# A change to a kernel

A Trainium2 kernel in raw Bass. Each change is traced through the code before it is run; then its result is given, and at the end why.

## The inputs

From the reference program:

~~~python
kernel_name = 'mk_decoder_postln_d1_seqx_r4_9ef18f'
~~~

The reference program's inputs, by name, type and shape:

~~~text
x: float32 [16, 128, 256]
ctx_1024: float32 [16, 128, 256]
L0_attn_wq_lin: float32 [256, 256]
L0_attn_bq_lin: float32 [256]
L0_attn_wk_lin: float32 [256, 256]
L0_attn_bk_lin: float32 [256]
L0_attn_wv_lin: float32 [256, 256]
L0_attn_bv_lin: float32 [256]
L0_attn_wq_loc: float32 [256, 256]
L0_attn_bq_loc: float32 [256]
L0_attn_wk_loc: float32 [256, 256]
L0_attn_bk_loc: float32 [256]
L0_attn_wv_loc: float32 [256, 256]
L0_attn_bv_loc: float32 [256]
L0_attn_wo: float32 [256, 256]
L0_attn_bo: float32 [256]
L0_attn_wg1: float32 [768, 256]
L0_attn_bg1: float32 [256]
L0_attn_wg2: float32 [256, 256]
L0_attn_bg2: float32 [256]
L0_attn_rel_bias: float32 [129, 16]
L0_attn_ln_g: float32 [256]
L0_attn_ln_b: float32 [256]
L0_xattn_Wq: float32 [256, 256]
L0_xattn_Wk: float32 [256, 256]
L0_xattn_Wv: float32 [256, 256]
L0_xattn_Wo: float32 [256, 256]
L0_ffn_router_weight: float32 [32, 256]
L0_ffn_router_bias: float32 [32]
L0_ffn_gate_w: float32 [32, 128, 256]
L0_ffn_up_w: float32 [32, 128, 256]
L0_ffn_down_w: float32 [32, 256, 128]
L0_ffn_shared_gate_w: float32 [256, 256]
L0_ffn_shared_up_w: float32 [256, 256]
L0_ffn_shared_down_w: float32 [256, 256]
~~~

## The kernel

This version passes the check below. Parts that the changes do not touch are left out, as marked.

~~~python
from contextlib import ExitStack
import concourse.bass as bass
import numpy as np
from concourse import mybir
F32 = mybir.dt.float32
F16 = mybir.dt.float16
ALU = mybir.AluOpType
ACT = mybir.ActivationFunctionType
AX_X = mybir.AxisListType.X
U32 = mybir.dt.uint32
P = 128
D = 256
KT = D // P
NB = 16
# ... lines 15 to 20 left out
NE = 32
NGRP = 4
EG = NE // NGRP
TOPK = 4
EI = 128
# ... lines 26 to 28 left out
NT = NB * TOPK + NE
CAP = NB * P + P
BLOCKS = CAP // P
NDEST = NB * P * TOPK
RW = D + 2
# ... lines 34 to 56 left out
def wait(eng, sem, value):
    if not isinstance(value, int) or value > 0:
        eng.wait_ge(sem, value)
def live(n, count=NB):
    return 0 <= n < count
# ... lines 62 to 67 left out
    def wait(self, pe, use, n):
        i = n + self.lags[use]
        for order in self.orders:
            k = order.index(use) if use in order else 0
            while use in order and i + k // len(order) >= 0:
                k -= 1
                prev = order[k % len(order)]
                tile = i + k // len(order) - self.lags[prev]
                if 0 <= tile < NB:
                    pe.wait_ge(self.emptied[prev], self.reads.get(prev, 1) * (tile + 1))
                    break
def decoder_kernel(nc, x, ctx_t, wcat, vecs, rowvecs, rel_bias, consts, masks, experts, rbias_d, out):
    es = ExitStack()
    with es:
        def sb(name, shape, dt=F32, st=es):
            return st.enter_context(nc.sbuf_tensor(name, shape, dt))
# ... lines 84 to 87 left out
        banks = [es.enter_context(nc.psum_tensor(f"bank{i}", [P, 512], F32)) for i in range(8)]
# ... lines 89 to 107 left out
        x_rows = nc.dram_tensor("x_rows", ((NE * BLOCKS + 1) * P, RW), U32, kind="Internal").ap()
# ... lines 109 to 112 left out
        with ExitStack() as st:
# ... lines 114 to 120 left out
            rows = s1("rows", [P, 4 * D])
# ... lines 122 to 209 left out
            with nc.Block() as block:
                @block.sync
                def _(sp):
                    sp.dma_start(xs[:, 0:4, :], x_tiles[:, 0:4, :]).then_inc(x_in[0], 16)
                    sp.dma_start(ident[:], consts[:, 0:P]).then_inc(const_in, 16)
                    sp.dma_start(vec[:], vecs).then_inc(const_in, 16)
                    sp.dma_start(par[:], masks).then_inc(const_in, 16)
                    sp.dma_start(rows[:], rowvecs.rearrange("(a n) -> a n", a=1).broadcast_to([P, 4 * D])
                                 ).then_inc(const_in, 16)
                    sp.wait_ge(pad_set, 3)
                    sp.dma_start(x_rows[NE * CAP:NE * CAP + P, :], padrow[:]).then_inc(padded, 16)
                    for c, (t, col, width) in enumerate(W_PIECES):
                        wait_split(sp, c - WB)
                        sp.dma_start(wst[:, c % WB, :, 0:width], w_tiles[:, :, t * W1COLS + col:t * W1COLS + col + width]).then_inc(w_in[c % WB], 16)
                        if c == 3:
                            sp.dma_start(rel[:].rearrange("p g h k -> p (g h k)"), rel_bias).then_inc(rel_in, 16)
                        if c in (1, 2, 5):
                            k = {1: 1, 2: 2, 5: 3}[c]
                            sp.dma_start(xs[:, 4 * k:4 * k + 4, :], x_tiles[:, 4 * k:4 * k + 4, :]).then_inc(x_in[k], 16)
                @block.gpsimd
                def _(pool):
# ... lines 231 to 255 left out
                    def hTlo(n):
                        if live(n):
                            pool.wait_ge(hThi_ready, n + 1)
                            pool.tensor_tensor(hT[:, n, 1], hTf[:, n % 2], hT[:, n, 0], ALU.subtract).then_inc(hTlo_ready, 1)
# ... lines 260 to 267 left out
                    def ma(n):
                        if live(n):
# ... lines 270 to 272 left out
                            pool.tensor_tensor(gt[:, s], gt[:, s], ldif[:, s], ALU.mult).then_inc(mixa, 1)
# ... lines 274 to 286 left out
                    def ld(n):
                        if live(n):
# ... lines 289 to 291 left out
                            pool.tensor_tensor(ldif[:, s], lwTf[:, s, 0:2], lwTf[:, s, 2:4], ALU.subtract).then_inc(ldif_r, 1)
                    def lwlo(n):
                        if live(n):
# ... lines 295 to 297 left out
                            pool.tensor_tensor(lwT_lo[:, s], lwTf[:, s], lwT_hi[:, s], ALU.subtract).then_inc(lwlo_r, 1)
                    def mlo(n):
                        if live(n):
# ... lines 301 to 303 left out
                            pool.tensor_tensor(mix_lo[:, s], mix[:, s], mix_hi[:, s], ALU.subtract).then_inc(mixlo_r, 1)
# ... lines 305 to 311 left out
                    def z1lo(n):
                        if live(n):
# ... lines 314 to 316 left out
                            pool.tensor_tensor(z1_lo[:, s], z1f[:, s], z1_hi[:, s], ALU.subtract).then_inc(z1lo_r, 1)
                    def vlo(n):
                        if live(n):
# ... lines 320 to 322 left out
                            pool.tensor_tensor(vloc_lo[:, s, :, 0:HD], vloc[:, s].rearrange("p (h d) -> p h d", h=NH), vloc_hi[:, s, :, 0:HD],
                                               ALU.subtract).then_inc(vlo_r, 1)
                    def kmh(n):
                        if live(n):
# ... lines 327 to 329 left out
                            for b in range(2):
                                pool.tensor_scalar(k_hi[:, s, :, b], kfull[:, s, 0], parq[:, b:b + 1], None, ALU.mult).then_inc(khi_r, 1)
                    def kml(n):
                        if live(n):
# ... lines 334 to 336 left out
                            for b in range(2):
                                pool.tensor_scalar(k_lo[:, s, :, b], kfull[:, s, 1], parq[:, b:b + 1], None, ALU.mult).then_inc(klo_r, 1)
# ... lines 339 to 356 left out
                def _(act):
                    def high_part(c):
                        t, col, width = W_PIECES[c]
                        act.wait_ge(w_in[c % WB], 16 * (c // WB + 1))
                        act.activation(w_parts[0][t][:, :, col:col + width], wst[:, c % WB, :, 0:width], ACT.Copy).then_inc(w_hi_done, 1)
# ... lines 362 to 373 left out
                    def hThi(n):
                        if live(n):
                            act.wait_ge(emptied["T"], n + 1)
                            act.wait_ge(hTf_part, n + 1)
                            act.activation(hT[:, n, 0], hTf[:, n % 2], ACT.Copy).then_inc(hThi_ready, 1)
                    def vhi(n):
                        if live(n):
# ... lines 381 to 383 left out
                            act.activation(vloc_hi[:, s, :, 0:HD], vloc[:, s].rearrange("p (h d) -> p h d", h=NH), ACT.Copy).then_inc(vhi_r, 1)
# ... lines 385 to 404 left out
                    def kvs_(n):
                        if live(n):
                            for k in range(KT):
                                act.wait_ge(filled[f"KV{k}"], n + 1)
                                wait(act, filled["NUM"], n - 1)
                                act.activation(kvs[:, n % 2, k], room[f"KV{k}"][:, 0:D + 1], ACT.Copy).then_inc(emptied[f"KV{k}"], 1)
                    def exps(n, g):
                        if live(n):
                            act.wait_ge(sc_part[g], (GH - 1) * (n + 1))
                            act.wait_ge(sc_rd[g], n + 1)
                            for j in range(GH):
                                done = act.activation(sc[:, g, j], sc[:, g, j], ACT.Exp, bias=mn[:, n % 2, g, j:j + 1], scale=-1.0)
                            done.then_inc(sc_exp[g], 1)
                    def pT_high(n, g):
                        if live(n):
                            act.wait_ge(pT_ps[g], n + 1)
                            wait(act, pv_ps, NG * n + g - 1)
                            act.activation(pT_hi[:, g % 2], pT_bank[g][:].rearrange("p (h k) -> p h k", h=GH), ACT.Copy).then_inc(pThi_r[g], 1)
                    def lwf(n):
                        if live(n):
# ... lines 425 to 428 left out
                            act.activation(lwTf[:, n % 2], room["TT"][:].rearrange("p (h k) -> p h k", h=4), ACT.Copy).then_inc(emptied["TT"], 1)
                    def lwhi(n):
                        if live(n):
                            act.wait_ge(emptied["TT"], n + 1)
                            wait(act, filled["Z1"], n - 1)
                            act.activation(lwT_hi[:, n % 2], lwTf[:, n % 2], ACT.Copy).then_inc(lwhi_r, 1)
# ... lines 435 to 441 left out
                    def z1hi(n):
                        if live(n):
                            act.wait_ge(emptied["Z1"], 2 * (n + 1))
                            wait(act, filled["Z2"], n - 1)
                            act.activation(z1_hi[:, n % 2], z1f[:, n % 2], ACT.Copy).then_inc(z1hi_r, 1)
# ... lines 447 to 453 left out
                    def mhi(n):
                        if live(n):
                            act.wait_ge(mixb, n + 1)
                            wait(act, filled["WO"], n - 1)
                            act.activation(mix_hi[:, n % 2], mix[:, n % 2], ACT.Copy).then_inc(mixhi_r, 1)
# ... lines 459 to 483 left out
                def _(dve):
# ... lines 485 to 493 left out
                    dve.tensor_scalar(halfbg2[:], vec[:, V_BG2:V_BG2 + 2], 0.5, None, ALU.mult).then_inc(halfbg_ready, 1)
                    dve.tensor_scalar(parq[:], par[:], QK_SCALE, None, ALU.mult).then_inc(parq_ready, 1)
                    dve.tensor_scalar(bo2[:, 0], rows[:, 3 * D:4 * D], 1.0, None, ALU.mult).then_inc(bo_ready, 1)
                    dve.wait_ge(bo_ready, 1)
                    dve.tensor_tensor(bo2[:, 1], rows[:, 3 * D:4 * D], bo2[:, 0], ALU.subtract).then_inc(bo_ready, 1)
# ... lines 499 to 509 left out
                    def xn_(n):
                        if live(n):
# ... lines 512 to 514 left out
                            dve.tensor_scalar(xn[:, s], xs[:, n], mv[:, s, 0:1], rstd[:, s], ALU.subtract, ALU.mult).then_inc(xn_ready, 1)
                    def kqa(n):
                        if live(n):
                            dve.wait_ge(filled["PJ1"], n + 1)
                            wait(dve, filled["NUM"], n - 1)
                            dve.tensor_tensor(kq[:, n % 2, 0:D], room["PJ1"][:, 0:D], rows[:, 0:D], ALU.add).then_inc(emptied["PJ1"], 1)
                    def vlin_(n):
                        if live(n):
                            dve.wait_ge(filled["PJ1"], n + 1)
                            wait(dve, filled["KV1"], n - 1)
                            dve.tensor_tensor(vlin[:, n % 2, 0:D], room["PJ1"][:, D:2 * D], rows[:, D:2 * D], ALU.add).then_inc(emptied["PJ1"], 1)
                    def vloc_(n):
                        if live(n):
                            dve.wait_ge(filled["PJ2"], n + 1)
                            wait(dve, vlo_r, n - 1)
                            dve.tensor_tensor(vloc[:, n % 2], room["PJ2"][:, 0:D], rows[:, 2 * D:3 * D], ALU.add).then_inc(emptied["PJ2"], 1)
# ... lines 531 to 542 left out
                    def qlo(n):
                        if live(n):
# ... lines 545 to 547 left out
                            for k in range(KT):
                                dve.scalar_tensor_tensor(q_lo[:, s, k], room["PJ4"][:, k * P:(k + 1) * P], vec[:, V_BQLOC + k:V_BQLOC + k + 1],
                                                         q_hi[:, s, k], ALU.add, ALU.subtract).then_inc(emptied["PJ4"], 1)
                    def kfl(n):
                        if live(n):
# ... lines 553 to 555 left out
                            for k in range(KT):
                                dve.scalar_tensor_tensor(kfull[:, s, 1, k], room["PJ5"][:, k * P:(k + 1) * P], vec[:, V_BKLOC + k:V_BKLOC + k + 1],
                                                         kfull[:, s, 0, k], ALU.add, ALU.subtract).then_inc(emptied["PJ5"], 1)
# ... lines 559 to 568 left out
                    def p_low(n, g):
                        if live(n):
                            dve.wait_ge(pThi_r[g], n + 1)
                            wait(dve, pv_ps, NG * n + g - 1)
                            dve.tensor_tensor(pT_lo[:, g % 2], pT_bank[g][:].rearrange("p (h k) -> p h k", h=GH), pT_hi[:, g % 2],
                                              ALU.subtract).then_inc(pT_rd[g], 1)
# ... lines 575 to 579 left out
                    def lw1(n):
                        if live(n):
# ... lines 582 to 584 left out
                            dve.tensor_tensor(lw[:, s, 1].rearrange("p (h d) -> p h d", h=NH), o_heads[:, :, 0:HD],
                                              rsum[:, s].unsqueeze(2).to_broadcast([P, NH, HD]), ALU.mult).then_inc(pv_rd, 1)
                    def lw0(n):
                        if live(n):
# ... lines 589 to 597 left out
                            dve.tensor_scalar(lw[:, s, 0], room["NUM"][:, 0:D], rden[:, s], None, ALU.mult).then_inc(emptied["NUM"], 1)
                    def yt_(n):
                        if live(n):
# ... lines 601 to 603 left out
                            dve.scalar_tensor_tensor(yt[:, s], xs[:, n], 4.0, room["WO"][:, 0:D], ALU.mult, ALU.add).then_inc(emptied["WO"], 1)
# ... lines 605 to 613 left out
                    def x1(n):
                        if live(n):
                            s = n % 2
                            dve.wait_ge(ln2_rstd, n + 1)
                            dve.tensor_scalar(xs[:, n], yt[:, s], mv2[:, s, 0:1], rstd2[:, s], ALU.subtract, ALU.mult).then_inc(x1_ready, 1)
# ... lines 619 to 643 left out
                def _(pe):
# ... lines 645 to 648 left out
                    def scores(n, g):
                        if live(n):
# ... lines 651 to 656 left out
                            for m in range(KT):
                                for t, (qq, kk) in enumerate(((q_hi, k_hi), (q_hi, k_lo), (q_lo, k_hi))):
                                    for j in (g, g + 1):
                                        r = slice(32 * j, 32 * j + 32)
                                        done = pe.matmul(sc_bank[j][:, m * 2 * P:(m + 1) * 2 * P], qq[r, s, m],
                                                         kk[r, s, m].rearrange("p b t -> p (b t)"), start=t == 0, stop=t == 2)
                                        if m == KT - 1 and t == 2:
                                            done.then_inc(sc_ps[j], 1)
# ... lines 665 to 740 left out
                    def gate1(n):
                        if live(n):
# ... lines 743 to 747 left out
                            for m in range(KT):
                                t = 0
                                for w, hp in ((w_hi, 0), (w_lo, 0), (w_hi, 1)):
                                    for k in range(6):
                                        part = (lwT_hi, lwT_lo)[hp][:, s, k] if k < 4 else hT[:, n, hp, k - 4]
# ... lines 753 to 809 left out
        c.sem, c.banks, c.x_rows, c.y_rows = sem, banks, x_rows, y_rows
# ... lines 811 to 827 left out
def chain(eng, sem, per, n):
    done = [0]
    def link(instruction):
        done[0] += 1
        instruction.then_inc(sem, 1)
        eng.wait_ge(sem, per * n + done[0])
# ... lines 834 to 837 left out
def cross_attention(nc, c, ctx_t, experts, consts, rbias_d, out):
    sem, banks, xs, w_hi, w_lo, ident, par, neghalf = c.sem, c.banks, c.xs, c.w_hi, c.w_lo, c.ident, c.par, c.neghalf
    ctx_tiles = ctx_t.rearrange("(k p) (b t) -> p k b t", p=P, t=P)
    shared = c
    with ExitStack() as st:
        def s2(name, shape, dt=F32):
            return st.enter_context(nc.sbuf_tensor(name, shape, dt))
# ... lines 845 to 944 left out
        with nc.Block() as block:
            @block.sync
            def _(sp):
                sp.dma_start(shared.tri[:], consts[:, P:2 * P]).then_inc(rc_in, 16)
                sp.dma_start(shared.first[:], consts[:, 2 * P:2 * P + NE]).then_inc(rc_in, 16)
                sp.dma_start(dest_f[:].rearrange("p n k -> p (n k)"), consts[:, 2 * P + 2 * NE + 1:]).then_inc(rc_in, 16)
                sp.dma_start(shared.rbias[:], rbias_d.rearrange("(a n) -> a n", a=1).broadcast_to([P, NE])).then_inc(rc_in, 16)
                def context(n):
                    if live(n):
                        wait(sp, clo_r, n - 1)
                        sp.dma_start(cst[:, n % 2], ctx_tiles[:, :, n]).then_inc(ctx_in[n % 2], 16)
                def expert(n, k):
                    if live(n):
                        wait(sp, we_lo_done[k], len(PIECES[k]) * n)
                        sp.dma_start(east[:, k], experts[:, n, k]).then_inc(we_in[k], 16)
                def spread_rows(n):
                    if live(n):
                        q = n % RR
                        sp.wait_ge(xhl_lo, n + 1)
                        wait(sp, shared.scattered[q], 16 * TOPK * (n // RR))
                        sp.dma_start(rows4[:, q, :, 0:D], xhl[:, n % 4].bitcast(U32).rearrange("p s d -> p (s d)").unsqueeze(1).to_broadcast([P, TOPK, D])
# ... lines 966 to 972 left out
            def _(pool):
# ... lines 974 to 976 left out
                def c_low(n):
                    if live(n):
# ... lines 979 to 981 left out
                        pool.tensor_tensor(c_lo[:, n % 2], cst[:, n % 2], c_hi[:, n % 2], ALU.subtract).then_inc(clo_r, 1)
                def x1_low(n):
                    if live(n):
                        pool.wait_ge(x1hi_r, n + 1)
                        pool.tensor_tensor(x1[:, n % 2, 1], xs[:, n], x1[:, n % 2, 0], ALU.subtract).then_inc(x1lo_r, 1)
                def we_low(n, k):
                    if live(n):
                        for j, piece in enumerate(PIECES[k]):
                            pool.wait_ge(we_hi_done[k], len(PIECES[k]) * n + j + 1)
                            pool.tensor_tensor(pair(shared.we_lo, piece, n), arrived(piece), pair(shared.we_hi, piece, n), ALU.subtract
                                               ).then_inc(we_lo_done[k], 1)
                def ao_low(n):
                    if live(n):
                        pool.wait_ge(aohi_r, n + 1)
                        pool.tensor_tensor(aox[:, n % 2, 1], ao[:, n % 2], aox[:, n % 2, 0], ALU.subtract).then_inc(aolo_r, 1)
# ... lines 997 to 1004 left out
                def xhl_low(n):
                    if live(n):
                        pool.wait_ge(xhl_hi, n + 1)
                        pool.tensor_tensor(xhl[:, n % 4, 1], xs[:, n], xhl[:, n % 4, 0], ALU.subtract).then_inc(xhl_lo, 1)
                def scatter(n, k):
                    if live(n):
# ... lines 1011 to 1015 left out
                        pool.indirect_dma_start(shared.x_rows, bass.IndirectOffsetOnAxis(ap=slot_ix[:, n, k:k + 1], axis=0),
# ... lines 1017 to 1030 left out
            def _(act):
                act.activation(shared.ident16[:], ident[:], ACT.Copy).then_inc(id16_r, 1)
                def c_high(n):
                    if live(n):
# ... lines 1035 to 1037 left out
                        act.activation(c_hi[:, n % 2], cst[:, n % 2], ACT.Copy).then_inc(chi_r, 1)
                def x1_high(n):
                    if live(n):
                        wait(act, filled["XT"], n - 1)
                        act.activation(x1[:, n % 2, 0], xs[:, n], ACT.Copy).then_inc(x1hi_r, 1)
                def x1T_(n):
                    if live(n):
                        act.wait_ge(filled["XT"], n + 1)
                        wait(act, filled["XPQ"], n - 1)
                        act.activation(x1T[:, n % 2], flipped("XT"), ACT.Copy).then_inc(emptied["XT"], 1)
                def we_high(n, k):
                    if live(n):
                        act.wait_ge(we_in[k], 16 * (n + 1))
                        for piece in PIECES[k]:
                            act.activation(pair(shared.we_hi, piece, n), arrived(piece), ACT.Copy).then_inc(we_hi_done[k], 1)
                def xk_high(n):
                    if live(n):
                        act.wait_ge(filled["XPK"], n + 1)
                        wait(act, xsc_ps[NG - 1], n - 1)
                        for b in range(2):
                            act.activation(xk_hi[:, n % 2, :, b], features("XPK"), ACT.Copy, scale=par[:, b:b + 1]).then_inc(xkhi_r, 1)
                def xq_high(n):
                    if live(n):
                        act.wait_ge(filled["XPQ"], n + 1)
                        wait(act, xsc_ps[NG - 1], n - 1)
                        act.activation(xq_hi[:, n % 2], features("XPQ"), ACT.Copy, scale=-QK_SCALE).then_inc(xqhi_r, 1)
                def xv_high(n):
                    if live(n):
                        act.wait_ge(filled["XPV"], n + 1)
                        wait(act, xpv_ps, NG * (n - 1))
                        act.activation(xv_hi[:, n % 2, :, 0:HD], of_heads("XPV"), ACT.Copy).then_inc(xvhi_r, 1)
                def exps(n, g):
                    if live(n):
                        act.wait_ge(xmn_r[g], n + 1)
                        wait(act, xpT_ps[g], n)
                        for j in range(GH):
                            done = act.activation(scx[:, g, j], sc_bank[g][:, j * P:(j + 1) * P], ACT.Exp, bias=mnx[:, n % 2, g, j:j + 1],
                                                  scale=-1.0)
                        done.then_inc(xsc_exp[g], 1)
                def pT_high(n, g):
                    if live(n):
                        act.wait_ge(xpT_ps[g], n + 1)
                        wait(act, xpv_ps, NG * n + g - 1)
                        act.activation(pTx_hi[:, g % 2], pT_bank[g][:].rearrange("p (h k) -> p h k", h=GH), ACT.Copy).then_inc(xpThi_r[g], 1)
                def ao_high(n):
                    if live(n):
                        act.wait_ge(xpv_rd, n + 1)
                        wait(act, filled["XT2"], n - 1)
                        act.activation(aox[:, n % 2, 0], ao[:, n % 2], ACT.Copy).then_inc(aohi_r, 1)
                def aT_(n):
                    if live(n):
                        act.wait_ge(filled["XT2"], n + 1)
                        wait(act, filled["XWO"], n - 1)
                        act.activation(aT[:, n % 2], flipped("XT2"), ACT.Copy).then_inc(emptied["XT2"], 1)
                def xhl_high(n):
                    if live(n):
# ... lines 1094 to 1096 left out
                        act.activation(xhl[:, n % 4, 0], xs[:, n], ACT.Copy).then_inc(xhl_hi, 1)
                def x2T_(n):
                    if live(n):
                        act.wait_ge(filled["TX"], n + 1)
                        act.activation(shared.xT[:, n], flipped("TX"), ACT.Copy).then_inc(emptied["TX"], 1)
# ... lines 1102 to 1129 left out
            def _(dve):
# ... lines 1131 to 1139 left out
                def p_low(n, g):
                    if live(n):
                        dve.wait_ge(xpThi_r[g], n + 1)
                        wait(dve, xpv_ps, NG * n + g - 1)
                        dve.tensor_tensor(pTx_lo[:, g % 2], pT_bank[g][:].rearrange("p (h k) -> p h k", h=GH), pTx_hi[:, g % 2],
                                          ALU.subtract).then_inc(xpT_rd[g], 1)
                def xk_low(n):
                    if live(n):
                        wait(dve, xsc_ps[NG - 1], n - 1)
                        dve.wait_ge(xkhi_r, 2 * (n + 1))
                        for b in range(2):
                            dve.scalar_tensor_tensor(xk_lo[:, n % 2, :, b], features("XPK"), par[:, b:b + 1], xk_hi[:, n % 2, :, b],
                                                     ALU.mult, ALU.subtract).then_inc(emptied["XPK"], 1)
                def xq_low(n):
                    if live(n):
                        dve.wait_ge(xqhi_r, n + 1)
                        dve.scalar_tensor_tensor(xq_lo[:, n % 2], features("XPQ"), -QK_SCALE, xq_hi[:, n % 2], ALU.mult, ALU.subtract
                                                 ).then_inc(emptied["XPQ"], 1)
                def xv_low(n):
                    if live(n):
                        dve.wait_ge(xvhi_r, n + 1)
                        dve.tensor_tensor(xv_lo[:, n % 2, :, 0:HD], of_heads("XPV"), xv_hi[:, n % 2, :, 0:HD], ALU.subtract).then_inc(emptied["XPV"], 1)
# ... lines 1162 to 1166 left out
                def ao_(n):
                    if live(n):
                        dve.wait_ge(xpv_rec, n + 1)
                        wait(dve, aolo_r, n - 1)
                        dve.tensor_tensor(ao[:, n % 2].rearrange("p (h d) -> p h d", h=NH), o_heads[:, :, 0:HD],
                                          rsx[:, n % 2].unsqueeze(2).to_broadcast([P, NH, HD]), ALU.mult).then_inc(xpv_rd, 1)
# ... lines 1173 to 1181 left out
                def x2(n):
                    if live(n):
                        s = n % 2
                        dve.wait_ge(xln_rstd, n + 1)
                        dve.tensor_scalar(xs[:, n], room["XWO"][:, 0:D], xmv[:, s, 0:1], xrstd[:, s], ALU.subtract, ALU.mult).then_inc(x2_ready, 1)
# ... lines 1187 to 1204 left out
                def picks(n):
                    if live(n):
# ... lines 1207 to 1211 left out
                        link(dve.tensor_tensor(cand[:, s, 0:NE].rearrange("p (g e) -> p g e", g=NGRP),
                                               sfc[:, s].rearrange("p (g e) -> p g e", g=NGRP),
                                               gmask[:, s].unsqueeze(2).to_broadcast([P, NGRP, EG]), ALU.mult))
# ... lines 1215 to 1223 left out
                def weights(n):
                    if live(n):
                        s = n % 2
                        link = chain(dve, weight_step, WEIGHT_STEPS, n)
                        link(dve.scalar_tensor_tensor(wraw[:, s], cout[:, s, 0:NE], TAKEN, score[:, s], ALU.is_equal, ALU.mult,
# ... lines 1229 to 1231 left out
                        link(dve.tensor_scalar(wt[:, s], wraw[:, s], winv[:, s], ROUTE_SCALE, ALU.mult, ALU.mult))
                def places(n):
                    if live(n):
# ... lines 1235 to 1239 left out
                        link(dve.tensor_tensor(ykey[:, s], slots[:, s], selc[:, s], ALU.mult))
# ... lines 1241 to 1249 left out
                def payload(n):
                    if live(n):
# ... lines 1252 to 1255 left out
                        link(dve.tensor_tensor(wpick[:, s], wpick[:, s], wt[:, s].unsqueeze(1).to_broadcast([P, TOPK, NE]), ALU.mult))
# ... lines 1257 to 1282 left out
            def _(pe):
# ... lines 1284 to 1286 left out
                W = (w_hi, w_lo)
                C = (c_hi, c_lo)
                def products(u, lhs, rhs, tiles, width, first=True):
                    for m in range(tiles):
                        t = 0
                        for x_, y_ in ((0, 0), (0, 1), (1, 0)):
                            for k in range(KT):
                                last = pe.matmul(room[u][:, m * width:(m + 1) * width], lhs(x_, k, m), rhs(y_, k, m),
                                                 start=first and t == 0, stop=t == 5)
                                t += 1
                    last.then_inc(filled[u], 1)
                def flip(u, source):
                    for part in range(2):
                        for k in range(KT):
                            last = pe.transpose(flipped(u)[:, part, k], source[:, part, k * P:(k + 1) * P], shared.ident16[:])
# ... lines 1302 to 1307 left out
                def q_proj(n):
                    if live(n):
                        wait_turn(pe, "XPQ", n)
                        pe.wait_ge(emptied["XT"], n + 1)
                        products("XPQ", lambda s, k, m: W[s][:, k, C_XQ + m * P:C_XQ + (m + 1) * P], lambda s, k, m: x1T[:, n % 2, s, k], KT, P)
                def k_proj(n):
                    if live(n):
                        wait_turn(pe, "XPK", n)
                        pe.wait_ge(clo_r, n + 1)
                        products("XPK", lambda s, k, m: W[s][:, k, C_XK + m * P:C_XK + (m + 1) * P], lambda s, k, m: C[s][:, n % 2, k], KT, P)
                def v_proj(n):
                    if live(n):
                        wait_turn(pe, "XPV", n)
                        pe.wait_ge(clo_r, n + 1)
                        products("XPV", lambda s, k, m: C[s][:, n % 2, k], lambda s, k, m: W[s][:, k, C_XV:C_XV + D], 1, D)
                def scores(n, g):
                    if live(n):
# ... lines 1325 to 1329 left out
                        for m in range(KT):
                            for t, (qq, kk) in enumerate(((xq_hi, xk_hi), (xq_hi, xk_lo), (xq_lo, xk_hi))):
                                for j in (g, g + 1):
                                    r = slice(32 * j, 32 * j + 32)
                                    done = pe.matmul(sc_bank[j][:, m * 2 * P:(m + 1) * 2 * P], qq[r, s, m],
                                                     kk[r, s, m].rearrange("p b t -> p (b t)"), start=t == 0, stop=t == 2)
                                    if m == KT - 1 and t == 2:
                                        done.then_inc(xsc_ps[j], 1)
# ... lines 1338 to 1361 left out
                def out_proj(n):
                    if live(n):
# ... lines 1364 to 1366 left out
                        products("XWO", lambda s, k, m: aT[:, n % 2, s, k], lambda s, k, m: W[s][:, k, C_XO:C_XO + D], 1, D, first=False)
# ... lines 1368 to 1400 left out
                    weighted(i - 4, 3)
                    transposed(i - 3, 1)
                    x1_T(i)
                    transposed(i - 3, 0)
                    k_proj(i - 2)
                    transposed(i - 3, 2)
                    q_proj(i - 1)
                    weighted(i - 3, 0)
def expert_layer(nc, c, consts, out):
    sem, banks, xs, W, ident, neghalf = c.sem, c.banks, c.xs, (c.w_hi, c.w_lo), c.ident, c.neghalf
    E = (c.we_hi, c.we_lo)
# ... lines 1412 to 1422 stand in the diff
            return st.enter_context(nc.sbuf_tensor(name, shape, dt))
        known = s3("known", [P, 1 + NE])
        place = known[:, 0:1]
        thr = s3("thr", [P, NB - 1])
        over = s3("over", [P, NE, NB - 1])
        PADC = NE // 2
        cnt = s3("cnt", [P, NE])
        ntile = s3("ntile", [P, NE])
        cums = s3("cums", [P, 2, PADC + NE])
        after = s3("after", [P, NE])
        taken = s3("taken", [P, NE])
        used = s3("used", [P, 1])
        block = s3("block", [P, 1])
        owner = s3("owner", [P, 1])
        diag = s3("diag", [P, 2, P])
        tile_e = s3("tile_e", [P, P], U32)
        tile_row = s3("tile_row", [P, P], U32)
        fill_row = s3("fill_row", [P, NE], U32)
        xg = s3("xg", [P, G, RW], U32)
        yo = s3("yo", [P, YO, D])
        with ExitStack() as before_tail:
            def s3t(name, shape, dt=F32):
                return before_tail.enter_context(nc.sbuf_tensor(name, shape, dt))
            sgate = s3t("sgate", [P, 2, KT, CW])
            shid = s3t("shid", [P, 2, KT, CW])
            sh_hi = s3t("sh_hi", [P, 2, KT, CW], F16)
            sh_lo = s3t("sh_lo", [P, 2, KT, CW], F16)
            gT = s3t("gT", [P, U, 2, KT, P], F16)
            eg = s3t("eg", [P, U, EI])
            eh = s3t("eh", [P, U, EI])
            eh_hi = s3t("eh_hi", [P, U, EI], F16)
            eh_lo = s3t("eh_lo", [P, U, EI], F16)
        yg = s3("yg", [P, YS, TOPK * D])
        ypair = s3("ypair", [P, 2, 2 * D])
        yquad = s3("yquad", [P, 2, D])
        ysum = s3("ysum", [P, 4, D])
        fin = s3("fin", [P, 4, D])
        fstats = s3("fstats", [P, 2, 6])
        fmv = s3("fmv", [P, 4, 2])
        fvar = s3("fvar", [P, 2, 1])
        frstd = s3("frstd", [P, 2, 1])
        k_in = sem("k_in")
        pads = sem("pads")
        fill_r, filled = sem("fill_r"), sem("filled")
        tab_step, tab_ps, tab_ready = sem("tab_step"), sem("tab_ps"), sem("tab_ready")
        sg_ps, su_ps, sd_ps = sem("sg_ps"), sem("su_ps"), sem("sd_ps")
        sg_r, shid_r, shhi_r, shlo_r, sacc_r = sem("sg_r"), sem("shid_r"), sem("shhi_r"), sem("shlo_r"), sem("sacc_r")
        gathered = [sem(f"gathered{k}") for k in range(G)]
        gt_ps, gt_r = sem("gt_ps"), sem("gt_r")
        gu_ps, eg_r, eh_r, ehhi_r, ehlo_r = sem("gu_ps"), sem("eg_r"), sem("eh_r"), sem("ehhi_r"), sem("ehlo_r")
        dn_ps, yo_r = sem("dn_ps"), sem("yo_r")
        stored = [sem(f"stored{k}") for k in range(YO)]
        y_in = [sem(f"y_in{k}") for k in range(YS)]
        pair_r, quad_r, ysum_r = sem("pair_r"), sem("quad_r"), sem("ysum_r")
# ... lines 1477 to 1485 stand in the diff
            @block_.sync
            def _(sp):
                sp.dma_start(known[:], consts[:, 2 * P + NE:2 * P + 2 * NE + 1]).then_inc(k_in, 16)
                sp.wait_ge(fill_r, 1)
                for half_ in range(2):
                    _, rows = nc.values_load_multi_w_load_instructions(
                        fill_row[0:1, half_ * NE // 2:(half_ + 1) * NE // 2], engines=[mybir.EngineType.SP], min_val=0, max_val=NE * CAP - P,
                        skip_runtime_bounds_check_because="an expert's rows start at a multiple of CAP and are at most CAP - P")
                    for v in rows:
                        sp.dma_start(c.x_rows[bass.ds(v, P), :], c.padrow[:]).then_inc(filled, 16)
                for q in range(RR):
                    sp.wait_ge(c.scattered[q], 16 * TOPK * len(range(q, NB, RR)))
                sp.wait_ge(c.padded, 16)
                sp.wait_ge(filled, 16 * NE)
                rows = [e * CAP for e in range(NE)]
# ... lines 1501 to 1514 stand in the diff
                    wait(sp, pair_r, n - YS + 1)
                    sp.dma_start(yg[:, n % YS], c.y_rows[n * P * TOPK:(n + 1) * P * TOPK, :].rearrange("(p k) d -> p (k d)", k=TOPK)
                                 ).then_inc(y_in[n % YS], 16)
                for p in range(4):
                    sp.wait_ge(sent[p], 16 * NB // 4)
            @block_.gpsimd
            def _(pool):
                pool.memset(cums[:, :, 0:PADC], 0.0).then_inc(pads, 1)
                for n in range(NT):
                    pool.wait_ge(yo_r, n + 1)
                    pool.indirect_dma_start(c.y_rows, bass.IndirectOffsetOnAxis(ap=xg_word(U32, n % G, 0), axis=0),
                                            yo[:, n % YO], None, bounds_check=NDEST - 1, oob_is_err=False).then_inc(stored[n % YO], 16)
# ... lines 1527 to 1536 left out
                        pool.tensor_tensor(frstd[:, n % 2], fvar[:, n % 2], neghalf[:], ALU.pow).then_inc(f_rstd, 1)
                unrolled(2, final)
            @block_.scalar
            def _(act):
                def shared_chunk(i, p, h):
                    n = i
                    if live(n, NCH):
                        act.wait_ge(sg_ps, n + 1)
                        wait(act, shid_r, n - 1)
                        act.activation(sgate[:, p], G_BANK[p][:].rearrange("p (m t) -> p m t", m=KT), ACT.Silu).then_inc(sg_r, 1)
                        act.wait_ge(shid_r, n + 1)
                        wait(act, sd_ps, n - 1)
# ... lines 1549 to 1569 stand in the diff
                    act.dma_start(out[n], fin[:, n % 4]).then_inc(sent[n % 4], 16)
            @block_.vector
            def _(dve):
                dve.tensor_scalar(fill_row[:], c.count[:], -1.0, None, ALU.add).then_inc(fill_r, 1)
                link = chain(dve, tab_step, TAB_STEPS, 0)
                link(dve.tensor_tensor(cnt[:], c.count[:], c.first[:], ALU.subtract))
                dve.wait_ge(k_in, 16)
                dve.wait_ge(pads, 1)
                link(dve.tensor_scalar(thr[:], known[:, 2:1 + NB], float(P), None, ALU.mult))
                link(dve.tensor_tensor(over[:], cnt[:].unsqueeze(2).to_broadcast([P, NE, NB - 1]),
                                       thr[:].unsqueeze(1).to_broadcast([P, NE, NB - 1]), ALU.is_gt))
# ... lines 1581 to 1590 left out
                link(dve.scalar_tensor_tensor(taken[:], after[:], 1.0, ntile[:], ALU.mult, ALU.mult, accum_out=used[:]))
                link(dve.scalar_tensor_tensor(block[:], owner[:], float(BLOCKS), place, ALU.mult, ALU.add))
                link(dve.tensor_tensor(block[:], block[:], used[:], ALU.subtract))
                link(dve.tensor_scalar(block[:], block[:], 1.0, float(NE * BLOCKS), ALU.add, ALU.min))
                link(dve.tensor_scalar(owner[:], owner[:], float(NE - 1), None, ALU.min))
                link(dve.tensor_scalar(diag[:, 0], ident[:], owner[:], None, ALU.mult))
                link(dve.tensor_scalar(diag[:, 1], ident[:], block[:], None, ALU.mult))
                dve.wait_ge(tab_ps, 1)
                dve.tensor_scalar(tile_row[:], TAB_BANK[:, P:2 * P], float(P), None, ALU.mult).then_inc(tab_ready, 1)
                dve.tensor_scalar(tile_e[:], TAB_BANK[:, 0:P], float(EI), None, ALU.mult).then_inc(tab_ready, 1)
                def shared_chunk(i, p, h):
                    n = i
                    if live(n, NCH):
                        dve.wait_ge(sg_r, n + 1)
                        dve.wait_ge(su_ps, n + 1)
                        wait(dve, shlo_r, n - 1)
                        dve.tensor_tensor(shid[:, p], U_BANK[p][:].rearrange("p (m t) -> p m t", m=KT), sgate[:, p], ALU.mult
                                          ).then_inc(shid_r, 1)
                        dve.wait_ge(shhi_r, n + 1)
                        wait(dve, sd_ps, n - 1)
                        dve.tensor_tensor(sh_lo[:, p], shid[:, p], sh_hi[:, p], ALU.subtract).then_inc(shlo_r, 1)
                    n, q = i - 1, 1 - p
                    if live(n, NCH):
                        dve.wait_ge(sd_ps, n + 1)
                        some = slice(n * CT, n * CT + CT)
                        dve.tensor_tensor(xs[:, some], D_BANK[q][:].rearrange("p (a d) -> p a d", a=CT), xs[:, some], ALU.add
# ... lines 1617 to 1636 stand in the diff
                    if live(n):
                        dve.wait_ge(pair_r, n + 1)
                        wait(dve, ysum_r, n - 1)
                        dve.tensor_tensor(yquad[:, n % 2], ypair[:, n % 2, 0:D], ypair[:, n % 2, D:2 * D], ALU.add).then_inc(quad_r, 1)
                        dve.wait_ge(quad_r, n + 1)
                        wait(dve, fin_r, n - 3)
                        dve.tensor_tensor(ysum[:, n % 4], yquad[:, n % 2], xs[:, n], ALU.add).then_inc(ysum_r, 1)
                        dve.wait_ge(ysum_r, n + 1)
                        wait(dve, f_mv, n - 1)
                        dve.bn_stats(fstats[:, p], ysum[:, n % 4]).then_inc(f_stat, 1)
                        dve.wait_ge(f_stat, n + 1)
# ... lines 1648 to 1652 left out
                    if live(n):
                        dve.wait_ge(f_rstd, n + 1)
                        wait(dve, sent[n % 4], 16 * (n // 4))
                        dve.tensor_scalar(fin[:, n % 4], ysum[:, n % 4], fmv[:, n % 4, 0:1], frstd[:, n % 2], ALU.subtract, ALU.mult
# ... lines 1657 to 1659 left out
            def _(pe):
                def products(o, lhs, rhs, tiles, width):
                    for m in range(tiles):
                        t = 0
                        for x_, y_ in ((0, 0), (0, 1), (1, 0)):
                            for k in range(KT):
                                done = pe.matmul(o[:, m * width:(m + 1) * width], lhs(x_, k, m), rhs(y_, k, m),
                                                 start=t == 0, stop=t == 5)
                                t += 1
                    return done
                def shared_chunk(i, p, h):
                    n = i
                    if live(n, NCH):
                        for col, bank, done in ((C_SG, G_BANK[p], sg_ps), (C_SU, U_BANK[p], su_ps)):
                            wait(pe, shid_r, n - 1)
                            products(bank, lambda s, k, m: W[s][:, k, col + m * P:col + (m + 1) * P],
                                     lambda s, k, m: c.xT[:, n * CT:(n + 1) * CT, s, k], KT, CW).then_inc(done, 1)
                    n, q = i - 1, 1 - p
                    if live(n, NCH):
                        H = (sh_hi, sh_lo)
                        pe.wait_ge(shlo_r, n + 1)
                        wait(pe, sacc_r, n - 1)
                        products(D_BANK[q], lambda s, k, m: H[s][:, q, k, m * P:(m + 1) * P],
                                 lambda s, k, m: W[s][:, k, C_SD:C_SD + D], CT, D).then_inc(sd_ps, 1)
                    if i == 0:
                        pe.wait_ge(tab_step, TAB_STEPS)
                        pe.matmul(TAB_BANK[:, 0:2 * P], c.ones[:], diag[:].rearrange("p s t -> p (s t)"), start=True, stop=True).then_inc(tab_ps, 1)
                unrolled(1, shared_chunk, NCH)
# ... lines 1688 to 1694 stand in the diff
                        if n >= NE and n % REGS == 0:
                            _, values = nc.values_load_multi_w_load_instructions(
                                tile_e[0:1, n - NE:n - NE + REGS], engines=[mybir.EngineType.PE], min_val=0, max_val=(NE - 1) * EI,
                                skip_runtime_bounds_check_because="the table's values are at most (NE - 1) * EI")
# ... lines 1699 to 1716 stand in the diff
                        pe.wait_ge(ehlo_r, n + 1)
                        wait(pe, yo_r, n - 1)
                        for t, (x_, y_) in enumerate(((0, 0), (0, 1), (1, 0))):
                            done = pe.matmul(DN_BANK[n % 2][:, 0:D].rearrange("p (h w) -> p h w", h=2), H[x_][:, n % U], E[y_][4][:, :, bass.ds(e, EI)],
                                             start=t == 0, stop=t == 2)
                        done.then_inc(dn_ps, 1)
                unrolled(LAG3, tile, NT)
def kernel(**inp):
    import concourse.bacc as bacc
    from concourse.bass_utils import run_bass_kernel_spmd
    a = {k: np.asarray(v) for k, v in inp.items()}
# ... lines 1728 to 1734 left out
def host_arrays(a):
# ... lines 1736 to 1751 left out
    first_row = np.arange(NE, dtype=np.float32) * CAP
# ... lines 1753 to 1755 left out
    gate, up = (a[F + n].transpose(2, 0, 1).reshape(KT, P, NE, EI).transpose(1, 2, 0, 3).reshape(P, NE, KT * EI) for n in ("gate_w", "up_w"))
    down = a[F + "down_w"].transpose(2, 0, 1)
    by_piece = np.concatenate([gate, up, down], axis=2).reshape(P, NB, 2, 6, EI).transpose(0, 1, 3, 2, 4)
# ... lines 1759 to 1762 left out
~~~

## The check

Each version is built for the chip and then run in the instruction-level simulator with its race detector on. The run must end, and the outputs must be finite and agree with the reference within bounds. A version can fail by a data race, a semaphore race, a deadlock, NaN or inf, wrong values, a read of memory that it has not written, or a refusal by the build. The simulator fills memory that was never written with NaN and refuses most reads of bytes that still belong to an earlier tile.

## Change 1, to the kernel above

~~~diff
--- before.py
+++ after.py
@@ -1412,11 +1412,12 @@
     CT = 2
     NCH = NB // CT
     CW = CT * P
-    U = 4
-    G = 16
-    YO = 6
+    U = 6
+    G = 20
+    YO = 8
     REGS = 16
-    LAG3 = 6
+    L_GT, L_GU, L_SILU, L_HI, L_DN, L_YO = 2, 4, 6, 7, 9, 10
+    LAG3 = L_YO
     YS = 4
     with ExitStack() as st:
         def s3(name, shape, dt=F32):
@@ -1477,9 +1478,9 @@
         f_stat, f_mv, f_var, f_rstd, fin_r = sem("f_stat"), sem("f_mv"), sem("f_var"), sem("f_rstd"), sem("fin_r")
         sent = [sem(f"sent{k}") for k in range(4)]
         G_BANK, U_BANK, D_BANK = banks[0:2], banks[2:4], banks[4:6]
-        TAB_BANK = banks[6]
-        GT_BANK = [b[:].bitcast(F16)[:, 0:2 * D].rearrange("p (s k t) -> p s k t", s=2, k=KT) for b in banks[6:8]]
-        GU_BANK, DN_BANK = banks[0:4], banks[4:6]
+        TAB_BANK = banks[5]
+        GT_BANK = [b[:].bitcast(F16)[:, 0:2 * D].rearrange("p (s k t) -> p s k t", s=2, k=KT) for b in banks[5:8]]
+        GU_BANK, DN_BANK = banks[0:3], banks[3:5]
         def xg_word(dt, q, w):
             return xg[:, q, D + w:D + w + 1].bitcast(dt)
         with nc.Block() as block_:
@@ -1501,14 +1502,14 @@
                 for n in range(NT):
                     if n == NE:
                         sp.wait_ge(tab_ready, 2)
-                    if n >= NE and n % G == 0:
+                    if n >= NE and n % REGS == 0:
                         _, rows = nc.values_load_multi_w_load_instructions(
-                            tile_row[0:1, n - NE:n - NE + G], engines=[mybir.EngineType.SP], min_val=0, max_val=NE * CAP,
+                            tile_row[0:1, n - NE:n - NE + REGS], engines=[mybir.EngineType.SP], min_val=0, max_val=NE * CAP,
                             skip_runtime_bounds_check_because="the table's rows are at most NE * CAP")
                     if n >= G:
                         m = n - G
                         sp.wait_ge(stored[m % YO], 16 * (m // YO + 1))
-                    sp.dma_start(xg[:, n % G], c.x_rows[bass.ds(rows[n % G] if n >= NE else rows[n], P), :]).then_inc(gathered[n % G], 16)
+                    sp.dma_start(xg[:, n % G], c.x_rows[bass.ds(rows[n % REGS] if n >= NE else rows[n], P), :]).then_inc(gathered[n % G], 16)
                 for q in range(YO):
                     sp.wait_ge(stored[q], 16 * NT // YO)
                 for n in range(NB):
@@ -1549,21 +1550,21 @@
                         act.activation(sh_hi[:, p], shid[:, p], ACT.Copy).then_inc(shhi_r, 1)
                 unrolled(0, shared_chunk, NCH)
                 def tile(i, s, h):
-                    n = i - 4
+                    n = i - L_GT
+                    if live(n, NT):
+                        act.wait_ge(gt_ps, n + 1)
+                        wait(act, gu_ps, n - U + 1)
+                        act.activation(gT[:, n % U], GT_BANK[n % len(GT_BANK)], ACT.Copy).then_inc(gt_r, 1)
+                    n = i - L_HI
                     if live(n, NT):
                         act.wait_ge(eh_r, n + 1)
                         wait(act, dn_ps, n - U + 1)
                         act.activation(eh_hi[:, n % U], eh[:, n % U], ACT.Copy).then_inc(ehhi_r, 1)
-                    n = i - 3
+                    n = i - L_SILU
                     if live(n, NT):
                         act.wait_ge(gu_ps, n + 1)
                         wait(act, eh_r, n - U + 1)
-                        act.activation(eg[:, n % U], GU_BANK[n % U][:, 0:EI], ACT.Silu).then_inc(eg_r, 1)
-                    n = i
-                    if live(n, NT):
-                        act.wait_ge(gt_ps, n + 1)
-                        wait(act, gu_ps, n - U + 1)
-                        act.activation(gT[:, n % U], GT_BANK[n % 2], ACT.Copy).then_inc(gt_r, 1)
+                        act.activation(eg[:, n % U], GU_BANK[n % len(GU_BANK)][:, 0:EI], ACT.Silu).then_inc(eg_r, 1)
                 unrolled(LAG3, tile, NT)
                 for n in range(NB):
                     act.wait_ge(fin_r, n + 1)
@@ -1617,20 +1618,21 @@
                                           ).then_inc(sacc_r, 1)
                 unrolled(1, shared_chunk, NCH)
                 def tile(i, s, h):
-                    n = i - 4
-                    if live(n, NT):
-                        dve.wait_ge(ehhi_r, n + 1)
-                        dve.tensor_tensor(eh_lo[:, n % U], eh[:, n % U], eh_hi[:, n % U], ALU.subtract).then_inc(ehlo_r, 1)
-                    n = i - 3
-                    if live(n, NT):
-                        dve.wait_ge(eg_r, n + 1)
-                        wait(dve, ehlo_r, n - U + 1)
-                        dve.tensor_tensor(eh[:, n % U], GU_BANK[n % U][:, EI:2 * EI], eg[:, n % U], ALU.mult).then_inc(eh_r, 1)
-                    n = i - 6
+                    n = i - L_YO
                     if live(n, NT):
                         dve.wait_ge(dn_ps, n + 1)
                         wait(dve, stored[n % YO], 16 * (n // YO))
                         dve.tensor_scalar(yo[:, n % YO], DN_BANK[n % 2][:, 0:D], xg_word(F32, n % G, 1), None, ALU.mult).then_inc(yo_r, 1)
+                    n = i - L_HI
+                    if live(n, NT):
+                        dve.wait_ge(ehhi_r, n + 1)
+                        wait(dve, dn_ps, n - U + 1)
+                        dve.tensor_tensor(eh_lo[:, n % U], eh[:, n % U], eh_hi[:, n % U], ALU.subtract).then_inc(ehlo_r, 1)
+                    n = i - L_SILU
+                    if live(n, NT):
+                        dve.wait_ge(eg_r, n + 1)
+                        wait(dve, ehlo_r, n - U + 1)
+                        dve.tensor_tensor(eh[:, n % U], GU_BANK[n % len(GU_BANK)][:, EI:2 * EI], eg[:, n % U], ALU.mult).then_inc(eh_r, 1)
                 unrolled(LAG3, tile, NT)
                 def final(i, p, h):
                     n = i
@@ -1688,7 +1690,7 @@
                 pe.wait_ge(sacc_r, NCH)
                 owners = [e * EI for e in range(NE)]
                 def tile(i, s, h):
-                    n = i - 2
+                    n = i - L_GU
                     if live(n, NT):
                         if n == NE:
                             pe.wait_ge(tab_ready, 2)
@@ -1699,18 +1701,18 @@
                             owners.extend(values)
                         e = owners[n]
                         pe.wait_ge(gt_r, n + 1)
-                        wait(pe, eh_r, n - U + 1)
-                        products(GU_BANK[n % U], lambda s_, k, m: E[s_][m * KT + k][:, 0, bass.ds(e, EI)], lambda s_, k, m: gT[:, n % U, s_, k], 2, P).then_inc(gu_ps, 1)
+                        wait(pe, eh_r, n - len(GU_BANK) + 1)
+                        products(GU_BANK[n % len(GU_BANK)], lambda s_, k, m: E[s_][m * KT + k][:, 0, bass.ds(e, EI)], lambda s_, k, m: gT[:, n % U, s_, k], 2, P).then_inc(gu_ps, 1)
                     n = i
                     if live(n, NT):
                         pe.wait_ge(gathered[n % G], 16 * (n // G + 1))
-                        wait(pe, gt_r, n - 1)
+                        wait(pe, gt_r, n - len(GT_BANK) + 1)
                         for part in range(2):
                             for k in range(KT):
-                                done = pe.transpose(GT_BANK[n % 2][:, part, k], xg[:].bitcast(F16)[:, n % G, (part * KT + k) * P:(part * KT + k + 1) * P],
+                                done = pe.transpose(GT_BANK[n % len(GT_BANK)][:, part, k], xg[:].bitcast(F16)[:, n % G, (part * KT + k) * P:(part * KT + k + 1) * P],
                                                     c.ident16[:])
                         done.then_inc(gt_ps, 1)
-                    n = i - 5
+                    n = i - L_DN
                     if live(n, NT):
                         e = owners[n]
                         H = (eh_hi, eh_lo)
~~~

### Trace

1. Hunks in order.
- Constants: U 4→6, G 16→20, YO 6→8, lags named, LAG3 10.
- Banks: TAB to bank 5, GT to 5..7, GU to 0..2, DN to 3..4.
- SP gather: register blocks follow REGS, slots follow G.
- ACT: gT, eh_hi and silu reordered and relagged.
- DVE: yo moved first, a `dn_ps` wait added to eh_lo.
- PE: GU and DN lags, with GU and transpose waits by bank count.

2. Counts. NT = 16·4 + 32 = 96. The closing wait `stored[q], 16 * NT // YO` is 192, and each of 8 semaphores gets 12 stores of 16, also 192. With LAG3 = 10 the last DVE trip i = 105 reaches tile 95, if `unrolled`, whose body is left out, runs NT + lag trips.

3. Does a gather overwrite a live slot? Gather 20 waits for `stored[0]` ≥ 16 (tile 0). Gather 95 has m = 75 and waits for `stored[3]` ≥ 160; tile 75 is the tenth store on that semaphore. A store follows `yo_r`, hence dn, eh, GU and the transposes, so all xg readers are finished. The next gather on a slot follows the previous one's consumption, so each `gathered[k]` has one DMA in flight. For yo, tile 8 waits for `stored[0]` ≥ 16 before rewriting slot 0, so `stored` has one in flight too. No two DMAs can fill one another's counts.

4. Registers on SP: loads happen at n = 32, 48, 64 and 80, taking `tile_row[n-32 : n-16]`, and `rows[n % REGS]` indexes 0..15 of that block. At n = 40, index 8 is tile_row word 8. That is the right row, and G no longer matters to it.

5. PE owners: at n = 48 the new load meets DN tile 43 in the same trip, so owners 43..47 remain needed beside 16 new ones: 21 values, against 19 before. The list is extended, not rewritten. The register allocator's limit is not printed; nothing visible makes 21 a refusal.

6. TAB_BANK now equals `D_BANK[1]`, bank 5. Does the shared expert overwrite the table? PE writes TAB at i = 0. Chunk 1 writes bank 5 only after `pe.wait_ge(shlo_r, n + 1)`, value 2. DVE issues the TAB reads `tile_row` and `tile_e` before its shared chunks, and `shlo_r` comes from later DVE instructions. The Trainium skill's Vector engine page has a DVE op's input consumed and the pipe drained before the next starts. Its stated exception is a read of just-written data, and this is a read followed by another engine's write, with several DVE ops between. The start=True matmuls overwrite the whole bank, but the table has been read. Nor can i = 0 block: DVE's tab wait comes before its chunks, and PE's chunk 0 needs no DVE result.

7. Tile-phase banks. PE waits for `sacc_r` ≥ NCH first, so G, U and D readers are finished before banks 0..7 take their new uses. The sets {0,1,2}, {3,4}, {5,6,7} are disjoint.
- GT: transpose n waits for `gt_r` ≥ n-2, so tile n-3 has been copied out.
- GU: n waits for `eh_r` ≥ n-2. The DVE product of n-3 followed `eg_r`, so both halves were read. ACT and DVE do not share a GU bank at once: eh(n) waits for eg(n).
- DN: n waits for `yo_r` ≥ n-1, the reader of tile n-2.

8. SBUF rings of six. gT waits for `gu_ps` ≥ n-5; eg for `eh_r` ≥ n-5; eh for `ehlo_r` ≥ n-5, which follows eh_hi's read; eh_hi and eh_lo for `dn_ps` ≥ n-5. Tile 6 needs count 1 in each, which is the finish of tile 0. Each closes on its own wait.

9. Deadlock? At trip i, PE GU(i-4) needs gT from ACT trip i-2 and eh(i-7) from DVE trip i-1. That DVE trip needs silu(i-7), ACT trip i-1, fed by PE trip i-3. Transpose(i) needs gT(i-3), ACT trip i-1. DN(i-9) needs ehlo from DVE trip i-2 and yo(i-11), DVE trip i-1, fed by PE trip i-2. ACT eh_hi(i-7) needs DVE trip i-1; DVE eh_lo(i-7) and eh(i-6) need ACT trip i. Every edge leads to an earlier point. SP's gather n needs the store of n-20, made after DVE trip n-10. No cycle.

10. The tail reuses bytes: `yg` onward is allocated after `before_tail` closes. The released block is now 27,648 bytes and the tail rings take 30,720, so ysum and fin also come to lie over eh, eh_hi and eh_lo. The first yg DMA follows all `stored` waits, which stand after every DN read; ysum and fin follow y_in. Ordered.

11. Space. The peak grows by xg 4·1032 = 4,128 and yo 2,048, total 6,176 bytes; the U growth hides under the larger tail. Kept tensors whose shapes follow from use:
- xs 16,384, experts 98,304, xT 16,384, seven 256-column weights in two halves 14,336: 145,408.
- Phase tensors: smalls 5,196, xg 20,640, yo 8,192, tail 30,720 + 96: 64,844.
- ident 512, ident16 256, ones 512, padrow 1,032, count and first 256, neghalf 4: 2,572.

Sum 212,824, against 212,992 for 208 KiB: 168 bytes spare. `shared.tri` (512) and `shared.rbias` (128) would pass the limit if still allocated here. Their allocation lines and the builder's exact reserve are left out, so a refusal is possible but not shown.

12. Legality: the transposes still write F16 in the first 1 KiB of a bank with unit step; GU writes 256 fp32 columns of one bank. Slices and dtypes are otherwise unchanged.

13. Weighing: no race, deadlock or stale read appears. The riskiest new sharing is bank 5, closed by `pe.wait_ge(shlo_r, n + 1)`. The main open risk is SBUF space, a build refusal, which the printed lines do not settle. A pass is forecast with moderate confidence.

Verdict before the run: it passes the check (chance of passing: 62 in 100).

### Result

The version was refused by the build.

~~~text
AssertionError: ran out of SBUF while allocating tensor fin (dt.float32[128, 4, 256]); need 4096B, have 3040B (base=226304, top=229344)
  line 1734, in kernel: decoder_kernel(nc, out=out, **aps)
  line 825, in decoder_kernel: expert_layer(nc, c, consts, out)
  line 1460, in expert_layer: fin = s3("fin", [P, 4, D])
  line 1424, in s3: return st.enter_context(nc.sbuf_tensor(name, shape, dt))
~~~

## Trying a fix

The message refuses `fin`, line 1460: it needs 4,096 bytes and has 3,040, so 1,056 are missing, and `fstats`, `fmv`, `fvar` and `frstd` still want at least 96. Step 11 left a refusal open; its 6,176 bytes of growth, `G = 20` (4,128) and `YO = 8` (2,048), set it off. `U = 6` adds no peak, since the 27,648 bytes of `before_tail` lie under the larger tail. A repair must free about 1,200 bytes. `yo` is dead once SP has passed every `stored[q]` wait, before the first `yg` load, yet it stays allocated beside the tail. Allocating it in `before_tail` lets the tail reuse its 8,192 bytes and keeps every new ring depth.

~~~diff
--- before.py
+++ after.py
@@ -1441,5 +1441,4 @@
         fill_row = s3("fill_row", [P, NE], U32)
         xg = s3("xg", [P, G, RW], U32)
-        yo = s3("yo", [P, YO, D])
         with ExitStack() as before_tail:
             def s3t(name, shape, dt=F32):
@@ -1454,4 +1453,5 @@
             eh_hi = s3t("eh_hi", [P, U, EI], F16)
             eh_lo = s3t("eh_lo", [P, U, EI], F16)
+            yo = s3t("yo", [P, YO, D])
         yg = s3("yg", [P, YS, TOPK * D])
         ypair = s3("ypair", [P, 2, 2 * D])
~~~

The tail base falls from 199,680 to 191,488. The released block of 35,840 bytes then ends at 227,328, below 229,344, and the tail ends near 222,300. The new sharing is `fin` and the small statistics over `yo`. Their writes follow `ysum`, which follows the `yg` loads, which SP issues after all stores have completed, so every `yo` reader is finished. Space is closed; what remains is a fault of the new pipeline that the refusal hid. Chance of passing: 77 in 100.

The patched version passed the check.

The build now places `fin` and the run passes, which confirms the space argument; the patched version was not run on a chip. The patch cures the fault and gives up neither overlap nor ring depth: `G`, `YO` and `U` keep their new values. That `ysum` follows the `yg` loads rests partly on the left-out code that raises `pair_r`. `xg`, unused after the stores as well, stays held beside the tail.

## Why change 1 failed

The deciding rule is that all tensors allocated at one moment must fit together, and a tensor that a closed scope has released no longer counts. It comes from the build's message and the `ExitStack` scopes. Before the change the same tail fitted: without the growth in the held rings, `fin` would have ended at 224,224.

On a chip. The build refuses this version, so no program exists and nothing reaches a chip.

The trace in hindsight. Step 11 went wrong at its end, and step 13 followed it. It reached "Sum 212,824, against 212,992 for 208 KiB: 168 bytes spare", noted that `shared.tri` (512) and `shared.rbias` (128) "would pass the limit", then left them out.

The printed code pointed to including them. `shared = c`, and `shared.first`, filled by the neighbouring DMA, is read later as `c.first` in `expert_layer`, whereas `cross_attention` uses buffers such as `cst` and `xhl` under plain names, likely from `s2`, whose calls are left out. With both, the sum is 213,464, already 472 over. A sum of only the recognised tensors is a lower bound, so 168 bytes spare was no ground for a pass.

Step 6 has a lesser fault: it took the drain as holding back every next Vector op, while the Trainium skill's Vector engine page adds that an op which is not held starts earlier. Its order for bank 5 was not what failed, and the patched version passes with it unchanged.

To carry over. When ring depths grow, add the bytes by lifetime at each allocation peak, separating tensors that stay held from those in a scope closed earlier. Treat a sum of the recognised tensors as a lower bound, so a margin smaller than tensors known to be missing points to a refusal.
